# A change to a kernel

A Trainium2 kernel in raw Bass. Each change is traced through the code before it is run; then its result is given, and at the end why.

## The inputs

The reference program's inputs, by name, type and shape:

~~~text
x: float32 [12500, 96]
src: int32 [412500]
dst: int32 [412500]
edge_attr_4: float32 [412500, 4]
edge_weight1: float32 [412500, 1]
L0_gnn_W_l0: float32 [1, 96]
L0_gnn_b_l0: float32 [96]
L0_gnn_W_l1: float32 [96, 96]
L0_gnn_b_l1: float32 [96]
L0_gnn_W00: float32 [96, 96]
L0_gnn_b00: float32 [96]
L0_gnn_W01: float32 [96, 96]
L0_gnn_b01: float32 [96]
L0_gnn_W10: float32 [96, 96]
L0_gnn_b10: float32 [96]
L0_gnn_W11: float32 [96, 96]
L0_gnn_b11: float32 [96]
L1_gnn_W_node: float32 [96, 96]
L1_gnn_b_node: float32 [96]
L1_gnn_g_node: float32 [96]
L1_gnn_beta_node: float32 [96]
L1_gnn_W_edge: float32 [4, 96]
L1_gnn_b_edge: float32 [96]
L1_gnn_g_edge: float32 [96]
L1_gnn_beta_edge: float32 [96]
L1_gnn_W_msg: float32 [288, 96]
L1_gnn_b_msg: float32 [96]
L1_gnn_g_msg: float32 [96]
L1_gnn_beta_msg: float32 [96]
~~~

## The kernel

This version passes the check below. Parts that the changes do not touch are left out, as marked.

~~~python
from contextlib import ExitStack
import concourse.bass as bass
from concourse import mybir
F32 = mybir.dt.float32
BF16 = mybir.dt.bfloat16
I32 = mybir.dt.int32
ALU = mybir.AluOpType
ACT = mybir.ActivationFunctionType
AX_X = mybir.AxisListType.X
P = 128
T = 26
W = 112
R = 32
CH = 4
CHUNKS = [(t, min(CH, T - t)) for t in range(0, T, CH)]
NC_ = len(CHUNKS)
V = 4
U = 2
# ... lines 19 to 24 stand in the diff
UN = 10
EPS = 1e-5
def slabs_of(edges):
    return -(-edges // (T * P * V)) * V
def inner_steps(n, npad, slabs):
    halves, step = slabs // U, NODE_TILES * P
    steps = min((n * (halves - 1) // halves - P) // step, npad // step, halves - 1)
    return max(steps // (V // U) * (V // U), 0)
GROUPS = [(0, (NC_ + 1) // 2 - 1), *((c, c) for c in range((NC_ + 1) // 2, NC_))]
def group_tiles(g):
    first, last = GROUPS[g]
    return CHUNKS[first][0], sum(CHUNKS[last])
def need(eng, sem, count):
    if not isinstance(count, int) or count > 0:
        eng.wait_ge(sem, count)
def opening(k):
    return isinstance(k, int) and k == 0
# ... lines 42 to 46 left out
def phases(eng, iters, start, body):
    body(0, 0)
    for lo, hi, late in ((1, start, 0), (start, min(start + 1, iters), 1), (start + 1, iters, 2)):
# ... lines 50 to 55 stand in the diff
    def of(self, ins):
        ins.then_inc(self.sem, 1)
    def wait(self, eng, name, i):
        eng.wait_ge(self.sem, len(self.names) * i + self.names.index(name) + 1)
def staged(eng, iters, width, plan, ahead=None, start=None, side=()):
    parts = V // U
    half = width // parts
    def beside(k, late, q):
        h, at = q // half, q % half
        for place, stage in side:
            if late > 0 and place == at:
                stage((k - start) * parts + h)
            if (late > 1 or (late and h)) and place == at + half:
                stage((k - start) * parts + h - 1)
    def body(k, late):
        if ahead:
            ahead(k)
        for q in range(width):
            beside(k, late, q)
            for lag, stage in plan:
                if q >= lag:
                    stage(k, q - lag)
# ... lines 78 to 87 stand in the diff
def chunk(q):
    t0, nt = CHUNKS[q % NC_]
    return q // NC_, q % NC_, t0, nt
def gnn_kernel(nc, a, out):
    NPAD, C = a["x_rows"].shape
    N = a["nodes"]
    E = a["edges"]
    S = slabs_of(E)
    ITERS = S // V
    STEP = NODE_TILES * P
    STEPS = NPAD // STEP
    TILES = NPAD // P
# ... lines 100 to 102 left out
    KW = a["w_hid0"].shape[0]
    KE = a["w_hid1"].shape[0]
    HEADS = S * NC_
# ... lines 106 to 111 left out
    with ctx:
        def sb(name, shape, dt=F32, where=ctx):
            return where.enter_context(nc.sbuf_tensor(name, shape, dt))
        stage = [0]
        def pools(where, **banks):
            stage[0] += 1
            return {n: [where.enter_context(nc.psum_tensor(f"ps{stage[0]}_{n}{i}", [P, 512], F32)) for i in range(k)]
                    for n, k in banks.items()}
        class Sems(dict):
            def __init__(self, where, block):
                self.block = block
                where.callback(self.clear)
# ... lines 124 to 131 left out
        head_i = sb("head_i", [1, HEADS], I32)
# ... lines 133 to 135 left out
        ident = sb("ident", [P, P])
        node_row = sb("node_row", [P, P])
        first = sb("first", [P, TILES])
        ones = sb("ones", [P, P])
# ... lines 140 to 143 left out
        w_hid1 = sb("w_hid1", [KE + 1, C + R], BF16)
# ... lines 145 to 191 left out
            def go(ins):
                count[0] += 1
                ins.then_inc(sem, 1)
                return count[0]
# ... lines 196 to 310 left out
        def edge_pass(name, table, y=None, split_edges=False, stats=False, last=False):
            K = KE + 1 if last else KW
            HC = C + R if last else C
            M = C1 if last else C
            with ExitStack() as st:
                idx = early_idx
                got = early_got + [sb(f"{name}_got{j}", [P, T * C], F32, st) for j in range(EARLY, V)]
                AT = 64 if stats else 0
                row = [sb(f"{name}_row{r}", [AT + K, T * P], BF16, st) for r in range(U)]
                hid = [sb(f"{name}_hid{i}", [P, CH * P], F32, st) for i in range(2)]
# ... lines 321 to 327 stand in the diff
                    w_q = [sb(f"{name}_w_q{r}", [P, NC_ * C], F32, st) for r in range(U)]
                    sq = [sb(f"{name}_sq{i}", [P, CH * C], F32, st) for i in range(2)]
                    spread = sb("spread", [C, P], F32, st)
                    slab_sq = sb("slab_sq", [C, S], F32, st)
                    tot = sb("tot", [P, 2 * C], F32, st)
                    mom = sb("mom", [P, 2 * C], F32, st)
                    var = sb("var", [P, C], F32, st)
                    nf_in = sb("nf_in", [P, NODE_TILES * C], F32, st)
                    q_idx = sb(f"{name}_q_idx", [P, T], I32, st)
# ... lines 337 to 343 stand in the diff
                    xt = sb("xt", [C1, STEP], F32, st)
# ... lines 345 to 348 left out
                    nf = sb("nf", [P, NODE_TILES * C], F32, st)
# ... lines 350 to 366 left out
                if split_edges:
# ... lines 368 to 375 left out
                    hid_p = [sb(f"hid_p{i}", [KE, C], BF16, st) for i in range(3)]
                    hid_t = sb("hid_t", [KE, C], F32, st)
# ... lines 378 to 392 stand in the diff
                    s.update(early)
                block = st.enter_context(nc.Block())
                def left(k, q):
                    return Q * k + q - 1
                def turn(k, j):
                    return PAIRS * k + j // U
                def load_rows(sp, r, slab):
                    src, n = (ea_parts, 3 * D + 1) if last else (w_parts, 4)
                    at = bass.ds(slab * (T * P), T * P)
                    for i in range(3):
                        sp.dma_start(row[r][AT + i * n:AT + (i + 1) * n, :], src[:, at]).then_inc(s[f"row{r}"], 16)
                    if last:
                        sp.dma_start(row[r][KE:KE + 1, :], near[bass.ds(slab, 1), :]).then_inc(s[f"row{r}"], 16)
                    if stats:
                        for i in range(3):
                            n = 3 * D + 1
                            sp.dma_start(srow[r][i * n:(i + 1) * n, :], ea_parts[:, at]).then_inc(s[f"srow{r}"], 16)
                ROWS = 16 * (4 if last else 3)
# ... lines 411 to 451 stand in the diff
                    v.wait_ge(s["part0"], n + 1)
                    m3 = tiles_of(ps["pre"][b], nt, C)
                    v.scalar_tensor_tensor(out=m3, in0=m3, scalar=0.0, in1=part_of(q, 0, nt)[:, :, 0:C],
                                           op0=ALU.max, op1=ALU.subtract).then_inc(s["rem"], 1)
                def second_part(act, q, b, n):
                    nt = CHUNKS[q % NC_][1]
                    act.wait_ge(s["rem"], n + 1)
                    act.copy(part_of(q, 1, nt)[:, :, 0:C], tiles_of(ps["pre"][b], nt, C)).then_inc(s["part1"], 1)
                def third_part(v, q, b, n):
                    nt = CHUNKS[q % NC_][1]
# ... lines 462 to 474 stand in the diff
                    nt = CHUNKS[q % NC_][1]
# ... lines 476 to 488 stand in the diff
                        v.nop(nofuse=True)
                        v.bn_aggr(mv1[:], parts[:]).then_inc(s["flush"], 1)
                        v.wait_ge(s["flush"], slab + 1)
# ... lines 492 to 498 stand in the diff
                    nt = CHUNKS[q % NC_][1]
                    v.wait_ge(s["sq"], n + 1)
                    need(v, s["sumsq"], n)
# ... lines 502 to 508 stand in the diff
                        v.memset(x[:, 0:CH * C1], 1.0)
                        v.memset(x[:, CH * C1:3 * CH * C1], 0.0)
# ... lines 511 to 527 left out
                    if split_edges:
# ... lines 529 to 536 left out
                        for x, m, to in ((hid_f[0], pick[0], w_hid0[:]), (hid_f[1], pick[1], w_hid1[0:KE, 0:C])):
                            K = x.shape[0]
# ... lines 539 to 544 left out
                            go(v.scalar_tensor_tensor(out=to, in0=hid_p[2][0:K, :], scalar=m[:, 2:3], in1=hid_t[0:K, :],
                                                      op0=ALU.mult, op1=ALU.add))
                            done()
# ... lines 548 to 554 stand in the diff
                    v.sem_inc(s["step"], 1)
# ... lines 556 to 576 left out
                def norm_nodes(v):
                    go, done = chain(v, s["norm"])
                    for i in range(2):
                        go(v.tensor_tensor(tot[:, i * C:(i + 1) * C], acc[i][:, 0:C], acc[i][:, C:2 * C], ALU.add))
# ... lines 581 to 587 stand in the diff
                    go(v.tensor_tensor(var[:], mom[:, C:2 * C], var[:], ALU.subtract))
# ... lines 589 to 597 left out
                    go(v.tensor_tensor(node_b[:], gb_node[:, C:2 * C], var[:], ALU.subtract))
# ... lines 599 to 605 stand in the diff
                                              "nf0", "nf1", "acc0", "acc1")))
# ... lines 607 to 613 left out
                def load_features(sp, i):
                    sp.wait_ge(s["step"], i + 1)
# ... lines 616 to 618 left out
                def first_layer(i):
                    nc.tensor.wait_ge(s["step"], i + 1)
                    on_pe.of(nc.tensor.matmul(ps["node"][0][0:C, 0:STEP], w_conv[l][0][0:C, :], sums[0:C, node_cols(i)],
                                              start=True, stop=True))
                def second_cols(i):
                    on_act.wait(nc.tensor, "z", i)
                    on_pe.of(nc.tensor.matmul(ps["node"][0][0:C, 0:STEP], w_conv[l][1][0:C, :], z[0:C, :], start=True, stop=True))
# ... lines 626 to 628 left out
                        mm = nc.tensor.transpose(ps["node"][0][:, t * C:(t + 1) * C], cols[:, t * P:(t + 1) * P], ident[0:C, 0:C])
# ... lines 630 to 633 left out
                        mm = nc.tensor.matmul(ps["node"][0][:, t * C:(t + 1) * C], z[:, t * P:(t + 1) * P], w_conv[l][1][:],
                                              start=True, stop=True)
# ... lines 636 to 639 left out
                        mm = nc.tensor.transpose(ps["node"][0][0:C, t * P:(t + 1) * P], xs[:, t * C:(t + 1) * C], ident[:])
# ... lines 641 to 644 left out
                        mm = nc.tensor.matmul(ps["node"][0][:, t * 2 * C:(t + 1) * 2 * C], xt[:, t * P:(t + 1) * P],
                                              w_wide[:, 0:2 * C], start=True, stop=True)
                    on_pe.of(mm)
                def node_products(i):
                    on_act.wait(nc.tensor, "pq", i)
                    for t in range(NODE_TILES):
                        mm = nc.tensor.matmul(ps["node"][0][:, t * C:(t + 1) * C], xt[:, t * P:(t + 1) * P],
                                              w_wide[:, 2 * C:3 * C], start=True, stop=True)
# ... lines 653 to 693 left out
                    on_dve.of(nc.vector.tensor_copy(rows_out[:], ps["node"][0][:, 0:NODE_TILES * C]))
# ... lines 695 to 698 left out
                    on_dve.of(v.scalar_tensor_tensor(out=node_y(i), in0=ps["node"][0][:, 0:NODE_TILES * C], scalar=0.0,
                                                     in1=node_y(i), op0=ALU.max, op1=ALU.add))
# ... lines 701 to 724 left out
                        on_dve.of(v.tensor_scalar(nf[:, t * C:(t + 1) * C], ps["node"][0][:, t * C:(t + 1) * C],
                                                  0.0, is_node[:, bass.ds(i * NODE_TILES + t, 1)], ALU.max, ALU.mult))
# ... lines 727 to 732 left out
                def end_step(i):
                    v = nc.vector
                    on_dve.wait(v, "rows" if split_edges else "acc1", i)
                    v.sem_inc(s["step"], 1)
                def add_features(i):
# ... lines 738 to 741 left out
                    on_dve.wait(v, "scaled", i)
                    on_dve.of(v.tensor_tensor(node_y(i), node_y(i), nf_in[:], ALU.add))
                    on_dve.wait(v, "added", i)
                    v.sem_inc(s["step"], 1)
                def node_stages(eng):
# ... lines 747 to 758 stand in the diff
                    at = end_at(w) // P * C
# ... lines 760 to 847 left out
                            v.tensor_copy(rows_end[w][:, 0:WIDE], ps["pre"][w][:, 0:WIDE]).then_inc(s["e_rows"], 1)
# ... lines 849 to 854 left out
                        v.scalar_tensor_tensor(out=end_y(w), in0=ps["pre"][w][:, 0:WIDE], scalar=0.0, in1=end_y(w),
                                               op0=ALU.max, op1=ALU.add).then_inc(s["e_res"], 1)
# ... lines 857 to 927 left out
                def node_steps(eng, lo, summed):
# ... lines 929 to 937 left out
                    if eng is nc.tensor and not last:
                        for sem, count in summed:
                            eng.wait_ge(sem, count)
                        eng.nop(nofuse=True)
                    if stages and lo < STEPS:
                        with eng.Fori(lo, STEPS) as i:
# ... lines 944 to 952 stand in the diff
                            for g in range(len(GROUPS)):
                                t0, t1 = group_tiles(g)
                                sp.wait_ge(s[f"got{j}{g}"], 16 * (t1 - t0) * k)
                                sp.nop(nofuse=True)
                        load_idx(sp, j, k * V + j)
                    def next_idx(k, j, final):
# ... lines 959 to 961 left out
                        elif not final:
# ... lines 963 to 976 stand in the diff
                            load_piece(sp, k)
                            if opening(k):
# ... lines 979 to 1010 left out
                def split_piece(v, k):
# ... lines 1012 to 1015 left out
                    for i in range(3):
                        part = e_p[:, i * n:(i + 1) * n]
                        ins = v.tensor_copy(part, rest)
# ... lines 1019 to 1023 left out
                def gpsimd_windows(gp):
                    def body(k):
                        for j in range(V):
                            for g, (_, end) in enumerate(GROUPS):
                                if not opening(k):
                                    gp.wait_ge(s["add"], Q * (k - 1) + NC_ * j + end + 1)
# ... lines 1030 to 1033 left out
                                    continue
                                for t in range(*group_tiles(g)):
# ... lines 1036 to 1051 stand in the diff
                        need(pe, s["part2"], left(k, q))
                        if last:
                            pe.wait_ge(s["hot_t"], Q * k + q + 1)
                            if c == 0:
                                pe.wait_ge(s[f"qc{j % U}"], turn(k, j) + 1)
# ... lines 1057 to 1063 stand in the diff
                        if c == 0:
                            need(pe, s[f"win{r}"], turn(k, j))
# ... lines 1066 to 1108 stand in the diff
                        j, c, _, _ = chunk(q)
                        if c < NC_ - 1:
# ... lines 1111 to 1117 stand in the diff
                            v.tensor_reduce(slab_sum[:, bass.ds(k * V + j, 1)], turned[r][0:C, :], AX_X, ALU.add).then_inc(s["ssum"], 1)
# ... lines 1119 to 1127 stand in the diff
                        j, c, _, _ = chunk(q)
                        for g, (start, _) in enumerate(GROUPS):
# ... lines 1130 to 1135 stand in the diff
                        if c == 0:
                            r = j % U
                            v.wait_ge(s[f"q{r}"], 16 * NC_ * (turn(k, j) + 1))
# ... lines 1139 to 1154 stand in the diff
                def sync_general(sp):
                    if split_edges:
# ... lines 1157 to 1194 left out
                def tensor_general(pe):
                    def body(k):
                        pe.wait_ge(s["row0"], ROWS * (k + 1))
                        if stats:
# ... lines 1199 to 1207 stand in the diff
                                mm = pe.matmul(ps["pre"][0][:, t * C:(t + 1) * C], hid[0][0:C if last else C1, t * P:(t + 1) * P],
                                               (w_e1 if last else w_e0)[:], start=True, stop=True)
                            mm.then_inc(s["pre"], 1)
                            pe.wait_ge(s["part2"], n + 1)
                            pe.nop(nofuse=True)
# ... lines 1213 to 1219 stand in the diff
                def scalar_general(act):
                    if split_edges:
                        repeat(act, ITERS, lambda k: copy_piece(act, k))
# ... lines 1223 to 1232 stand in the diff
                    repeat(act, S, body)
                def vector_general(v):
                    if split_edges:
                        repeat(v, ITERS, lambda k: split_piece(v, k))
                    def body(k):
# ... lines 1238 to 1243 left out
                        for c, (t0, nt) in enumerate(CHUNKS):
                            n = k * NC_ + c
                            if last:
# ... lines 1247 to 1253 stand in the diff
                                if c == 0:
                                    v.wait_ge(s["qgot"], 16 * T * (k + 1))
                                at = got[0][:, t0 * C:(t0 + nt) * C]
                                v.tensor_tensor(at, at, got[1][:, t0 * C:(t0 + nt) * C], ALU.add).then_inc(s["qadd"], 1)
                                v.wait_ge(s["qadd"], 2 * n + 1)
# ... lines 1259 to 1264 stand in the diff
                            with v.Fori(0, NW) as w:
# ... lines 1266 to 1273 stand in the diff
                                at = sums[0:M, bass.ds(w * P, P)]
                                v.tensor_tensor(at, at, ps["win"][0][0:M, 0:P], ALU.add).then_inc(s["win0"], 1)
# ... lines 1276 to 1278 left out
                        v.drain().then_inc(s["slab"], 1)
                    repeat(v, S, body)
                    if last:
                        v.tensor_reduce(slab_sum[:, 0:1], sums[0:C, :], AX_X, ALU.add).then_inc(s["ssum"], 1)
                        v.wait_ge(s["ssum"], 1)
# ... lines 1284 to 1292 stand in the diff
                            eng.wait_ge(s["step"], STEPS + 1)
                            eng.wait_ge(s["n_out"], (16 if split_edges else 48) * STEPS + 1)
# ... lines 1295 to 1298 left out
                def _(sp):
# ... lines 1300 to 1315 left out
                def _(gp):
                    both(gp, gpsimd_windows, gpsimd_general)
                @block.tensor
                def _(pe):
                    if last:
                        pe.wait_ge(s["f_in"], 2)
# ... lines 1322 to 1328 stand in the diff
                    pe.nop(nofuse=True)
                    both(pe, tensor_windows, tensor_general)
                @block.scalar
                def _(act):
                    if split_edges:
                        act.wait_ge(s["wf"], 16)
                        for bank, at in cuts:
                            act.copy(bank, w_f[:, at]).then_inc(s["wx"], 1)
# ... lines 1337 to 1358 left out
                        v.tensor_copy(sumsq[:], squares).then_inc(s["summed"], 1)
# ... lines 1360 to 1375 left out
        def finish(y):
            BANK, BANKS, TURN = 5, 4, 10
# ... lines 1378 to 1440 left out
                            v.bn_stats(parts[:, t * 6:(t + 1) * 6], tile(t)).then_inc(s["st"], 1)
# ... lines 1442 to 1500 left out
def kernel(x, src, dst, edge_attr_4, edge_weight1, **w):
# ... lines 1502 to 1504 left out
    N, C = x.shape
    E = src.shape[0]
    S = slabs_of(E)
    EPAD = S * T * P
    NPAD = -(-N // (UN * NODE_TILES * P)) * UN * NODE_TILES * P
# ... lines 1510 to 1545 left out
        "node_row": np.tile(np.arange(P, dtype=f32), (P, 1)),
        "is_node": (np.arange(NPAD) < N).astype(f32).reshape(-1, P).T,
        "first": np.tile(np.arange(0, NPAD, P, dtype=f32), (P, 1)),
# ... lines 1549 to 1573 left out
~~~

## The check

Each version is built for the chip and then run in the instruction-level simulator with its race detector on. The run must end, and the outputs must be finite and agree with the reference within bounds. A version can fail by a data race, a semaphore race, a deadlock, NaN or inf, wrong values, a read of memory that it has not written, or a refusal by the build. The simulator fills memory that was never written with NaN and refuses most reads of bytes that still belong to an earlier tile.

## Change 1, to the kernel above

~~~diff
--- before.py
+++ after.py
@@ -19,6 +19,9 @@
 LEAD = 2
 EARLY = 2
 NB = 4
+AHEAD = 2
+SUMS = AHEAD + 3
+FOLDS = SUMS + 1
 Q = V * NC_
 QH = U * NC_
 NODE_TILES = 2
@@ -50,6 +53,18 @@
         if lo < hi:
             with eng.Fori(lo, hi) as k:
                 body(k, late)
+class Rounds:
+    def __init__(self, sem, rounds, step, first, places):
+        self.sem, self.rounds, self.step, self.first, self.places = sem, rounds, step, first, places
+        self.names, self.by_round = tuple(places), True
+    def of(self, ins):
+        if not self.by_round:
+            ins.then_inc(self.sem, 1)
+    def wait(self, eng, name, i):
+        if self.by_round:
+            eng.wait_ge(self.rounds, i * self.step + self.first + self.places[name] + 1)
+        else:
+            eng.wait_ge(self.sem, len(self.names) * i + self.names.index(name) + 1)
 class Marks:
     def __init__(self, sem, *names):
         self.sem, self.names = sem, names
@@ -78,10 +93,11 @@
                 elif not opening(k):
                     stage(k - 1, q - lag + width)
     phases(eng, iters, iters if start is None else start, body)
-    for place, stage in side:
-        if place >= half and start < iters:
-            stage((iters - start) * parts - 1)
-    for q in range(max(lag for lag, _ in plan)):
+    rounds = max(lag for lag, _ in plan)
+    for q in range(max([rounds, *(place - half + 1 for place, _ in side)])):
+        for place, stage in side:
+            if place == half + q and start < iters:
+                stage((iters - start) * parts - 1)
         for lag, stage in plan:
             if q < lag:
                 stage(iters - 1, width + q - lag)
@@ -321,7 +337,9 @@
                 msg = [sb(f"{name}_msg{i}", [P, CH * C], F32, st) for i in range(2)] if last else None
                 part = [sb(f"{name}_part{i}", [P, 3 * CH * C1], BF16, st) for i in range(NB)]
                 folded = sb(f"{name}_folded", [W, C1], F32, st)
-                hot = [sb(f"{name}_hot{i}", [P, CH * P], BF16, st) for i in range(2)]
+                hots = sb(f"{name}_hot", [P, NB * CH * W], BF16, st)
+                hot = [hots[:, i * CH * W:(i + 1) * CH * W] for i in range(NB)]
+                hot_wide = hots[:, 0:CH * P]
                 dst = sb(f"{name}_dst", [P, T], F32, st)
                 off = sb(f"{name}_off", [P, CH], F32, st)
                 if last:
@@ -337,7 +355,7 @@
                 WIDE, TW = 2 * NODE_TILES * C, 2 * NODE_TILES
                 if stats:
                     srow = [row[r][0:KE, :] for r in range(U)]
-                    feat = [sb(f"{name}_feat{i}", [C, CH * P], F32, st) for i in range(2)]
+                    feat = sb(f"{name}_feat", [C, CH * P], F32, st)
                     parts = sb(f"{name}_parts", [C, NC_ * 6], F32, st)
                     mv1 = sb(f"{name}_mv1", [C, 2], F32, st)
                     xs = sb("xs", [P, NODE_TILES * C], F32, st)
@@ -378,15 +396,16 @@
                     tail_f = sb("tail_f", [KE + 1, R], F32, st)
                     hid_loads = [(hid_f[0], a["w_hid0"]), (hid_f[1], a["w_hid1"]), (pick[0], a["pick0"]),
                                  (pick[1], a["pick1"]), (tail_f, a["tail"])]
-                ps = pools(st, hid=1, pre=2, win=2, own=1, **(dict(feat=1, node=1) if stats else dict(f=1, tot=1) if last else dict(node=1, e=1)))
+                ps = pools(st, hid=2, pre=2, win=2, **(dict(feat=1, node=1) if stats else dict(own=1, f=1) if last else dict(node=1, e=1)))
                 if split_edges:
                     pieces = -(-COLS // 512)
                     wide = -(-COLS // pieces)
                     cuts = [(x[:, 0:min(wide, COLS - c * wide)], slice(c * wide, min((c + 1) * wide, COLS)))
-                            for c, x in enumerate([*ps["hid"], *ps["pre"], *ps["win"], *ps["node"], *ps["own"]][:pieces])]
+                            for c, x in enumerate([*ps["hid"], *ps["pre"], *ps["win"], *ps["node"]][:pieces])]
                     assert len(cuts) == pieces and D * PIECE <= 512
-                iota = ps["own"][0][:, CH * C:CH * C + P]
-                squares = ps["own"][0][:, 0:CH * C]
+                iota = [x[:, CH * C:CH * C + P] for x in ((ps["own"] * 2) if last else ps["pre"])]
+                squares = ps["own"][0][:, 0:CH * C] if last else None
+                totals = ps["f"][0][:, C:3 * C] if last else None
                 turned = [x[:, 512 - W:512] for x in ps["win"]]
                 s = Sems(st, name)
                 if split_edges:
@@ -411,41 +430,37 @@
                 def load_idx(sp, j, slab):
                     load_slab_idx(sp, idx[j], slab, s[f"idx{j}"])
                 w_hid = w_hid1 if last else w_hid0_at if stats else w_hid0
-                def hidden(pe, r, q, n):
+                def hidden(pe, r, q, b, free):
                     t0, nt = CHUNKS[q % NC_]
-                    need(pe, s["rhid"], n)
+                    need(pe, s["rhid"], free)
                     if last:
-                        need(pe, s["hot_t"], n)
-                    pe.matmul(ps["hid"][0][0:HC, 0:nt * P], w_hid[:], row[r][AT:AT + K, t0 * P:(t0 + nt) * P],
-                              start=True, stop=True).then_inc(s["hid"], 1)
-                def features(pe, r, q, b, n, free):
+                        need(pe, s["hot_t"], free)
+                    return pe.matmul(ps["hid"][b][0:HC, 0:nt * P], w_hid[:], row[r][AT:AT + K, t0 * P:(t0 + nt) * P],
+                                     start=True, stop=True)
+                def features(pe, r, q, n):
                     t0, nt = CHUNKS[q % NC_]
                     need(pe, s["rf"], n)
-                    pe.matmul(ps["feat"][0][0:C, 0:nt * P], w_hid1[0:KE, 0:C], srow[r][:, t0 * P:(t0 + nt) * P],
-                              start=True, stop=True).then_inc(s["f"], 1)
-                def relu_hidden(act, q, b, n, free):
+                    return pe.matmul(ps["feat"][0][0:C, 0:nt * P], w_hid1[0:KE, 0:C], srow[r][:, t0 * P:(t0 + nt) * P],
+                                     start=True, stop=True)
+                def relu_hidden(act, q, b):
                     nt = CHUNKS[q % NC_][1]
-                    act.wait_ge(s["hid"], n + 1)
-                    need(act, s["pre"], free)
-                    act.activation(hid[b][0:C, 0:nt * P], ps["hid"][0][0:C, 0:nt * P], ACT.Relu).then_inc(s["rhid"], 1)
-                def relu_features(act, q, b, n, free):
+                    act.activation(hid[b][0:C, 0:nt * P], ps["hid"][b][0:C, 0:nt * P], ACT.Relu).then_inc(s["rhid"], 1)
+                def relu_features(act, q, n):
                     nt = CHUNKS[q % NC_][1]
-                    act.wait_ge(s["f"], n + 1)
-                    need(act, s["bn"], free)
-                    act.activation(feat[b][:, 0:nt * P], ps["feat"][0][0:C, 0:nt * P], ACT.Relu).then_inc(s["rf"], 1)
+                    need(act, s["bn"], n)
+                    act.activation(feat[:, 0:nt * P], ps["feat"][0][0:C, 0:nt * P], ACT.Relu).then_inc(s["rf"], 1)
                 def tiles_of(x, nt, stride):
                     return x[:, 0:nt * stride].rearrange("p (t c) -> p t c", c=stride)[:, :, 0:C]
                 def part_of(q, i, nt):
                     at = part[q % NB][:, i * CH * C1:i * CH * C1 + nt * C1]
                     return at.rearrange("p (t c) -> p t c", c=C1)
-                def relu_message(act, q, b, n, free, part_free):
+                def relu_message(act, q, b, n, free):
                     nt = CHUNKS[q % NC_][1]
                     m3 = tiles_of(ps["pre"][b], nt, C)
                     act.wait_ge(s["add"], n + 1)
                     if last:
                         need(act, s["sq"], free)
                         act.activation(tiles_of(msg[b], nt, C), m3, ACT.Relu).then_inc(s["msg"], 1)
-                    need(act, s["seg"], part_free)
                     act.activation(part_of(q, 0, nt)[:, :, 0:C], m3, ACT.Relu).then_inc(s["part0"], 1)
                 def subtract_first(v, q, b, n):
                     nt = CHUNKS[q % NC_][1]
@@ -462,13 +477,13 @@
                     v.wait_ge(s["part1"], n + 1)
                     v.tensor_tensor(part_of(q, 2, nt)[:, :, 0:C], tiles_of(ps["pre"][b], nt, C), part_of(q, 1, nt)[:, :, 0:C],
                                     ALU.subtract).then_inc(s["part2"], 1)
-                def sum_tile(pe, bank, hot_b, q, t, start, stop):
+                def sum_tile(pe, bank, q, t, start, stop):
                     parts = part[q % NB][:].rearrange("p (i x) -> p i x", i=3)[:, :, t * C1:t * C1 + M]
-                    return pe.matmul(bank[0:W, 0:3 * M].rearrange("p (i c) -> p i c", i=3), hot_b[:, t * W:(t + 1) * W], parts,
+                    return pe.matmul(bank[0:W, 0:3 * M].rearrange("p (i c) -> p i c", i=3), hot[q % NB][:, t * W:(t + 1) * W], parts,
                                      start=start, stop=stop)
-                def sum_columns(pe, bank, hot_b, q, t, start, stop):
+                def sum_columns(pe, bank, q, t, start, stop):
                     for i in range(3):
-                        mm = pe.matmul(bank[0:M, 0:P], part_of(q, i, CH)[:, t, 0:M], hot_b[:, t * P:(t + 1) * P],
+                        mm = pe.matmul(bank[0:M, 0:P], part_of(q, i, CH)[:, t, 0:M], hot_wide[:, t * P:(t + 1) * P],
                                        start=start and i == 0, stop=stop and i == 2)
                     return mm
                 def square_message(act, q, b, n, sq_free):
@@ -476,13 +491,13 @@
                     act.wait_ge(s["msg"], n + 1)
                     need(act, s["sumsq"], sq_free)
                     act.activation(tiles_of(sq[b], nt, C), tiles_of(msg[b], nt, C), ACT.Square).then_inc(s["sq"], 1)
-                def batch_statistics(v, slab, q, b, n):
+                def batch_statistics(v, slab, q, n):
                     nt = CHUNKS[q % NC_][1]
                     c = q % NC_
                     v.wait_ge(s["rf"], n + 1)
                     if c == 0:
                         need(v, s["flush"], slab)
-                    v.bn_stats(parts[:, c * 6:(c + 1) * 6], feat[b][:, 0:nt * P]).then_inc(s["bn"], 1)
+                    v.bn_stats(parts[:, c * 6:(c + 1) * 6], feat[:, 0:nt * P]).then_inc(s["bn"], 1)
                     if c == NC_ - 1:
                         v.wait_ge(s["bn"], n + 1)
                         need(v, s["keep"], slab)
@@ -492,7 +507,6 @@
                         v.tensor_copy(slab_mv[:, bass.ds(slab * 2, 2)], mv1[:]).then_inc(s["keep"], 1)
                 def add_gathered(v, j, q, b, n):
                     t0, nt = CHUNKS[q % NC_]
-                    v.wait_ge(s["pre"], n + 1)
                     at = ps["pre"][b][:, 0:nt * C]
                     v.tensor_tensor(at, at, got[j][:, t0 * C:(t0 + nt) * C], ALU.add).then_inc(s["add"], 1)
                 def add_squares(v, q, b, n):
@@ -502,7 +516,8 @@
                     v.tensor_tensor(squares[:, 0:nt * C], squares[:, 0:nt * C], sq[b][:, 0:nt * C], ALU.add).then_inc(s["sumsq"], 1)
                 def prepare(v):
                     if not split_edges:
-                        v.tensor_copy(iota, node_row[:])
+                        for x in iota[:1 if last else 2]:
+                            v.tensor_copy(x, node_row[:])
                     for i in range(2):
                         v.memset(hid[i][64:P, :], 1.0)
                     for x in part:
@@ -548,7 +563,8 @@
                         go(v.tensor_copy(w_hid1[:, C:C + R], tail_f[:]))
                         v.wait_ge(s["const"], 16 * len(consts))
                         v.wait_ge(s["wp2"], len(cuts))
-                        go(v.tensor_copy(iota, node_row[:]))
+                        for x in iota:
+                            go(v.tensor_copy(x, node_row[:]))
                         done()
                         v.wait_ge(s["cols"], 16)
                     v.drain().then_inc(s["init"], 1)
@@ -581,7 +597,7 @@
                     done()
                     v.drain().then_inc(s["t_in"], 1)
                     v.wait_ge(s["t_pe"], 1)
-                    go(v.tensor_scalar(mom[:], ps["tot"][0][:, 0:2 * C], 1.0 / N, None, ALU.mult))
+                    go(v.tensor_scalar(mom[:], totals, 1.0 / N, None, ALU.mult))
                     done()
                     go(v.tensor_tensor(var[:], mom[:, 0:C], mom[:, 0:C], ALU.mult))
                     done()
@@ -599,7 +615,8 @@
                     done()
                 START = max(1, ITERS - STEPS // PAIRS) if last else FIRST
                 l = 1 if stats else 0
-                on_pe = Marks(s["n_pe"], *(("a", "b", "turn") if split_edges else ("a", "b", "turn", "pq", "nf")))
+                on_pe = Rounds(s["n_pe"], s["round"], QH, START * Q,
+                               dict(a=7, b=9, turn=11) if split_edges else dict(a=7, b=9, turn=13, pq=15, nf=QH + 3))
                 on_act = Marks(s["n_act"], *(("z", "cols", "sums") if split_edges else ("z", "clear", "root", "y", "xt", "pq", "sq")))
                 on_dve = Marks(s["n_dve"], *(("rows",) if split_edges else ("scaled", "added") if last else
                                              ("y", "stat0", "stat1", "aggr0", "aggr1", "recip", "shift", "x0", "x1",
@@ -747,12 +764,12 @@
                     if last:
                         return [(3, add_features)] if eng is nc.vector else []
                     if split_edges:
-                        return {nc.tensor: [(4, first_layer), (6, second_cols), (8, turn_cols)],
-                                nc.scalar: [(5, relu_z), (7, relu_cols), (10, store_h1)],
-                                nc.vector: [(9, copy_rows), (13, end_step)]}[eng]
-                    return {nc.tensor: [(4, first_layer), (6, second_rows), (10, turn_x2), (12, message_products), (QH, node_products)],
-                            nc.scalar: [(5, relu_z), (5, clear_sums), (8, root_y), (11, copy_x2), (13, store_pq), (QH + 2, square_nf)],
-                            nc.vector: [(7, residual), (9, layer_norm), (QH + 1, relu_nf), (QH + 3, add_nf), (QH + 3, end_step)]}[eng]
+                        return {nc.tensor: [(7, first_layer), (9, second_cols), (11, turn_cols)],
+                                nc.scalar: [(8, relu_z), (10, relu_cols), (13, store_h1)],
+                                nc.vector: [(12, copy_rows), (16, end_step)]}[eng]
+                    return {nc.tensor: [(7, first_layer), (9, second_rows), (13, turn_x2), (15, message_products), (QH + 3, node_products)],
+                            nc.scalar: [(8, relu_z), (8, clear_sums), (11, root_y), (14, copy_x2), (16, store_pq), (QH + 5, square_nf)],
+                            nc.vector: [(10, residual), (12, layer_norm), (QH + 4, relu_nf), (QH + 6, add_nf), (QH + 6, end_step)]}[eng]
                 def end_at(w):
                     return NPAD - (END - 2 * w) * STEP
                 def end_y(w):
@@ -944,9 +961,9 @@
                             for _, stage in stages:
                                 stage(i)
                 def sync_windows(sp):
-                    def free(sem, k, j):
+                    def free(lag, k, j):
                         if not opening(k) or j >= U:
-                            sp.wait_ge(s[sem], Q * k + NC_ * (j - U + 1))
+                            sp.wait_ge(s["round"], Q * k + NC_ * (j - U + 1) + lag)
                             sp.nop(nofuse=True)
                     def slab_idx(k, j):
                         if not opening(k):
@@ -963,14 +980,14 @@
                             slab_idx(k + 1, j + LEAD - V)
                     def slab_rows(k, j):
                         r = j % U
-                        free("hid", k, j)
-                        if stats:
-                            free("f", k, j)
+                        free(0, k, j)
                         load_rows(sp, r, k * V + j)
                         if last:
-                            free("pre", k, j)
-                            for c in range(NC_):
-                                h = sp.value_load(head_i[0:1, bass.ds((k * V + j) * NC_ + c, 1)], min_val=0, max_val=N - R)
+                            free(AHEAD, k, j)
+                            _, near_heads = nc.values_load_multi_w_load_instructions(
+                                head_i[0:1, bass.ds((k * V + j) * NC_, NC_)], engines=(mybir.EngineType.SP,), min_val=0, max_val=N - R,
+                                skip_runtime_bounds_check_because="the preparation clamps head_i")
+                            for c, h in enumerate(near_heads):
                                 sp.dma_start(w_q[r][C:C + R, c * C:(c + 1) * C], q_rows[bass.ds(h, R), :]).then_inc(s[f"q{r}"], 16)
                     def body(k, late, final=False):
                         if split_edges:
@@ -1036,16 +1053,20 @@
                                     gather(gp, table, got[j], idx[j], t, s[f"got{j}{g}"])
                     repeat(gp, ITERS, body)
                 def tensor_windows(pe):
+                    def final(k):
+                        return isinstance(k, int) and k == ITERS - 1
                     def hidden_rows(k, q):
                         j, c, _, _ = chunk(q)
                         r = j % U
                         if c == 0:
                             pe.wait_ge(s[f"row{r}"], ROWS * (turn(k, j) + 1))
-                        hidden(pe, r, q, Q * k + q)
+                        mm = hidden(pe, r, q, q % 2, left(k, q))
                         if stats:
                             if c == 0:
                                 pe.wait_ge(s[f"srow{r}"], 48 * (turn(k, j) + 1))
-                            features(pe, r, q, q % 2, Q * k + q, left(k, q))
+                            mm = features(pe, r, q, Q * k + q)
+                        if opening(k) and q < AHEAD:
+                            mm.then_inc(s["round"], 1)
                     def pre(k, q):
                         j, c, t0, nt = chunk(q)
                         pe.wait_ge(s["rhid"], Q * k + q + 1)
@@ -1057,7 +1078,7 @@
                         for t in range(nt):
                             mm = pe.matmul(ps["pre"][q % 2][:, t * C:(t + 1) * C], hid[q % 2][0:P if last else C1, t * P:(t + 1) * P],
                                            w_q[j % U][:, c * C:(c + 1) * C] if last else w_e0[:], start=True, stop=True)
-                        mm.then_inc(s["pre"], 1)
+                        mm.then_inc(s["round"], 1)
                     def segment(k, q):
                         j, c, t0, nt = chunk(q)
                         r = j % U
@@ -1066,43 +1087,47 @@
                         pe.wait_ge(s["part2"], Q * k + q + 1)
                         pe.wait_ge(s["hot"], Q * k + q + 1)
                         for t in range(nt):
-                            mm = sum_tile(pe, ps["win"][r], hot[q % 2], q, t, t0 + t == 0, t0 + t == T - 1)
-                        mm.then_inc(s["seg"], 1)
+                            mm = sum_tile(pe, ps["win"][r], q, t, t0 + t == 0, t0 + t == T - 1)
+                        if final(k) and q >= Q - (SUMS - AHEAD):
+                            mm.then_inc(s["round"], 1)
                     def turn_window(k, q):
                         j, c, _, _ = chunk(q)
                         if c == NC_ - 1:
                             pe.wait_ge(s["wsum"], k * V + j + 1)
-                            pe.transpose(turned[j % U][0:M, :], folded[:, 0:M], ident[0:W, 0:W]).then_inc(s["turned"], 1)
+                            mm = pe.transpose(turned[j % U][0:M, :], folded[:, 0:M], ident[0:W, 0:W])
+                            if final(k) and q == Q - 1:
+                                mm.then_inc(s["round"], 1)
                     def summed(i):
                         for r in range(U):
                             pe.wait_ge(s[f"win{r}"], i + START * PAIRS)
-                    staged(pe, ITERS, Q, [(0, hidden_rows), (1, pre), (4, turn_window), (3, segment)],
-                           start=START, side=([] if last else [(4, summed)]) + node_stages(pe))
+                    staged(pe, ITERS, Q, [(SUMS, segment), (0, hidden_rows), (FOLDS, turn_window), (AHEAD, pre)],
+                           start=START, side=([] if last else [(7, summed)]) + node_stages(pe))
                 def scalar_windows(act):
-                    plan = [(0, lambda k, q: relu_hidden(act, q, q % 2, Q * k + q, left(k, q)))]
-                    if stats:
-                        plan += [(0, lambda k, q: relu_features(act, q, q % 2, Q * k + q, left(k, q)))]
+                    def hidden_cols(k, q):
+                        act.wait_ge(s["round"], Q * k + q + 1)
+                        relu_hidden(act, q, q % 2)
+                        if stats:
+                            relu_features(act, q, Q * k + q)
                     def message(k, q):
-                        part_free = Q * k + q - NB + 1
-                        relu_message(act, q, q % 2, Q * k + q, left(k, q), part_free)
-                    plan += [(2, lambda k, q: second_part(act, q, q % 2, Q * k + q)), (1, message)]
+                        relu_message(act, q, q % 2, Q * k + q, left(k, q))
+                    plan = [(0, hidden_cols), (AHEAD, message), (AHEAD, lambda k, q: second_part(act, q, q % 2, Q * k + q))]
                     if last:
-                        plan += [(1, lambda k, q: square_message(act, q, q % 2, Q * k + q, left(k, q)))]
+                        plan += [(AHEAD, lambda k, q: square_message(act, q, q % 2, Q * k + q, left(k, q)))]
                     staged(act, ITERS, Q, plan, ahead=(lambda k: copy_piece(act, k)) if split_edges else None,
                            start=START, side=node_stages(act))
                 def vector_windows(v):
+                    def rounds(k, q):
+                        return Q * k + q + 1
                     def near_rows(k, q):
                         nt = chunk(q)[3]
-                        v.wait_ge(s["hid"], Q * k + q + 1)
-                        need(v, s["pre"], left(k, q))
-                        v.tensor_scalar(hid[q % 2][C:C + R, 0:nt * P], ps["hid"][0][C:C + R, 0:nt * P],
+                        v.wait_ge(s["round"], rounds(k, q))
+                        v.tensor_scalar(hid[q % 2][C:C + R, 0:nt * P], ps["hid"][q % 2][C:C + R, 0:nt * P],
                                         0.0, None, ALU.is_equal).then_inc(s["hot_t"], 1)
                     def fold_window(k, q):
                         j, c, _, _ = chunk(q)
                         if c == NC_ - 1:
                             bank = ps["win"][j % U]
-                            v.wait_ge(s["seg"], Q * k + q + 1)
-                            need(v, s["turned"], k * V + j)
+                            v.wait_ge(s["round"], rounds(k, q + SUMS))
                             v.tensor_reduce(folded[:, 0:M], bank[0:W, 0:3 * M].rearrange("p (i c) -> p c i", i=3), AX_X,
                                             ALU.add).then_inc(s["wsum"], 1)
                     def add_window(k, q):
@@ -1111,7 +1136,7 @@
                             return
                         b = v.value_load(base_i[0:1, bass.ds(k * V + j, 1)], min_val=0, max_val=N - W)
                         r = j % U
-                        v.wait_ge(s["turned"], k * V + j + 1)
+                        v.wait_ge(s["round"], rounds(k, q + FOLDS))
                         need(v, s[f"win{1 - r}"], turn(k, j) + r)
                         at = sums[0:M, bass.ds(b, W)]
                         if last:
@@ -1119,9 +1144,9 @@
                         v.tensor_tensor(at, at, turned[r][0:M, :], ALU.add).then_inc(s[f"win{r}"], 1)
                     def one_hot(k, q):
                         j, _, t0, nt = chunk(q)
-                        need(v, s["seg"], left(k, q))
-                        v.tensor_tensor(hot[q % 2][:, 0:nt * W].rearrange("p (t w) -> p t w", w=W),
-                                        iota[:, 0:W].unsqueeze(1).to_broadcast([P, nt, W]),
+                        v.wait_ge(s["round"], rounds(k, q + AHEAD))
+                        v.tensor_tensor(hot[q % NB][:, 0:nt * W].rearrange("p (t w) -> p t w", w=W),
+                                        iota[q % 2][:, 0:W].unsqueeze(1).to_broadcast([P, nt, W]),
                                         rel[:, bass.ds((k * V + j) * T + t0, nt)].unsqueeze(2).to_broadcast([P, nt, W]),
                                         ALU.is_equal).then_inc(s["hot"], 1)
                     def add_rows(k, q):
@@ -1130,6 +1155,7 @@
                             if c == start:
                                 t0, t1 = group_tiles(g)
                                 v.wait_ge(s[f"got{j}{g}"], 16 * (t1 - t0) * (k + 1))
+                        v.wait_ge(s["round"], rounds(k, q + AHEAD))
                         add_gathered(v, j, q, q % 2, Q * k + q)
                     def add_constants(k, q):
                         j, c, _, _ = chunk(q)
@@ -1139,16 +1165,14 @@
                             at = w_q[r][C:C + R, :].rearrange("p (k c) -> p k c", c=C)
                             v.tensor_tensor(at, at, ps["f"][0][C:C + R, 0:C].unsqueeze(1).to_broadcast([R, NC_, C]),
                                             ALU.add).then_inc(s[f"qc{r}"], 1)
-                    plan = [(3, lambda k, q: third_part(v, q, q % 2, Q * k + q)),
-                            (4, fold_window), (2, one_hot)]
+                    plan = [(0, near_rows)] if last else []
+                    plan += [(AHEAD, one_hot), (AHEAD, add_rows), (SUMS, fold_window),
+                             (AHEAD, lambda k, q: subtract_first(v, q, q % 2, Q * k + q))]
+                    if stats:
+                        plan += [(0, lambda k, q: batch_statistics(v, k * V + chunk(q)[0], q, Q * k + q))]
+                    plan += [(AHEAD, lambda k, q: third_part(v, q, q % 2, Q * k + q)), (FOLDS, add_window)]
                     if last:
-                        plan += [(0, near_rows)]
-                    plan += [(2, lambda k, q: subtract_first(v, q, q % 2, Q * k + q))]
-                    if stats:
-                        plan += [(0, lambda k, q: batch_statistics(v, k * V + chunk(q)[0], q, q % 2, Q * k + q))]
-                    plan += [(1, add_rows), (4, add_window)]
-                    if last:
-                        plan += [(0, add_constants), (2, lambda k, q: add_squares(v, q, q % 2, Q * k + q))]
+                        plan += [(0, add_constants), (AHEAD, lambda k, q: add_squares(v, q, q % 2, Q * k + q))]
                     staged(v, ITERS, Q, plan, ahead=(lambda k: split_piece(v, k)) if split_edges else None,
                            start=START, side=node_stages(v))
                 NW = TILES
@@ -1199,9 +1223,9 @@
                             pe.wait_ge(s["srow0"], 48 * (k + 1))
                         for c, (t0, nt) in enumerate(CHUNKS):
                             n = k * NC_ + c
-                            hidden(pe, 0, c, n)
+                            hidden(pe, 0, c, 0, n).then_inc(s["hid"], 1)
                             if stats:
-                                features(pe, 0, c, 0, n, n)
+                                features(pe, 0, c, n).then_inc(s["f"], 1)
                             pe.wait_ge(s["rhid"], n + 1)
                             need(pe, s["part2"], n)
                             for t in range(nt):
@@ -1213,7 +1237,7 @@
                             with pe.Fori(0, NW) as w:
                                 pe.wait_ge(s["hot"], n * NW + w + 1)
                                 for t in range(nt):
-                                    mm = sum_columns(pe, ps["win"][0], hot[0], c, t, t == 0, t == nt - 1)
+                                    mm = sum_columns(pe, ps["win"][0], c, t, t == 0, t == nt - 1)
                                 mm.then_inc(s["win1"], 1)
                             pe.drain().then_inc(s["seg"], 1)
                     repeat(pe, S, body)
@@ -1223,10 +1247,14 @@
                     def body(k):
                         for c in range(NC_):
                             n = k * NC_ + c
-                            relu_hidden(act, c, 0, n, n)
+                            act.wait_ge(s["hid"], n + 1)
+                            need(act, s["pre"], n)
+                            relu_hidden(act, c, 0)
                             if stats:
-                                relu_features(act, c, 0, n, n)
-                            relu_message(act, c, 0, n, n, n)
+                                act.wait_ge(s["f"], n + 1)
+                                relu_features(act, c, n)
+                            need(act, s["seg"], n)
+                            relu_message(act, c, 0, n, n)
                             second_part(act, c, 0, n)
                             if last:
                                 square_message(act, c, 0, n, n)
@@ -1247,7 +1275,7 @@
                                 v.wait_ge(s["hid"], n + 1)
                                 v.sem_inc(s["hot_t"], 1)
                             if stats:
-                                batch_statistics(v, k, c, 0, n)
+                                batch_statistics(v, k, c, n)
                             if c == 0:
                                 v.wait_ge(s["ggot"], 16 * T * (k + 1))
                             if last:
@@ -1259,6 +1287,7 @@
                                 at3 = at.rearrange("p (t c) -> p t c", c=C)
                                 v.tensor_tensor(at3, at3, c_all[:].unsqueeze(1).to_broadcast([P, nt, C]), ALU.add).then_inc(s["qadd"], 1)
                                 v.wait_ge(s["qadd"], 2 * n + 2)
+                            v.wait_ge(s["pre"], n + 1)
                             add_gathered(v, 0, c, 0, n)
                             subtract_first(v, c, 0, n)
                             third_part(v, c, 0, n)
@@ -1266,8 +1295,8 @@
                                 v.tensor_scalar(off[:, 0:nt], dst[:, t0:t0 + nt], first[:, bass.ds(w, 1)], None,
                                                 ALU.subtract).then_inc(s["off"], 1)
                                 v.wait_ge(s["off"], n * NW + w + 1)
-                                v.tensor_tensor(hot[0][:, 0:nt * P].rearrange("p (t w) -> p t w", w=P),
-                                                iota.unsqueeze(1).to_broadcast([P, nt, P]),
+                                v.tensor_tensor(hot_wide[:, 0:nt * P].rearrange("p (t w) -> p t w", w=P),
+                                                iota[0].unsqueeze(1).to_broadcast([P, nt, P]),
                                                 off[:, 0:nt].unsqueeze(2).to_broadcast([P, nt, P]),
                                                 ALU.is_equal).then_inc(s["hot"], 1)
                                 v.wait_ge(s["win1"], n * NW + w + 1)
@@ -1284,9 +1313,11 @@
                 def both(eng, windows, general):
                     flag = eng.value_load(fits[:], min_val=0, max_val=1)
                     with eng.If(flag == 1):
+                        on_pe.by_round = True
                         windows(eng)
                         end_steps(eng)
                     with eng.Else():
+                        on_pe.by_round = False
                         general(eng)
                         node_steps(eng, 0, [(s["slab"], S)])
                         if not last and eng is nc.sync:
@@ -1322,7 +1353,7 @@
                         pe.matmul(ps["f"][0][:, 0:C], spread[:], w_msg_e[:], start=True, stop=False)
                         pe.matmul(ps["f"][0][:, 0:C], ones[0:1, :], b_msg[:], start=False, stop=True).then_inc(s["f_pe"], 1)
                         pe.wait_ge(s["t_in"], 1)
-                        pe.matmul(ps["tot"][0][:, 0:2 * C], ones[:], tot[:], start=True, stop=True).then_inc(s["t_pe"], 1)
+                        pe.matmul(totals, ones[:], tot[:], start=True, stop=True).then_inc(s["t_pe"], 1)
                     pe.wait_ge(s["init"], 1)
                     if stats:
                         pe.wait_ge(s["whid"], 16)
~~~

### Trace

1. The hunks in order.
 - Constants AHEAD=2, SUMS=5 and FOLDS=6.
 - Class `Rounds`, and the tail of `staged`.
 - `hots` of four slots, plus a `hot_wide` view; `feat` single.
 - Pools: `hid` two banks; `own` only in the last pass, and `tot` folded into `f`. `iota` moves into the `pre` banks, except in the last pass.
 - Helpers lose their waits on `hid`, `f`, `pre` and `seg`. `prepare` and the split setup write `iota`; `totals` is read by `mom`.
 - `on_pe` becomes round-based, and node places shift.
 - SP waits on `round`, and head loads are batched.
 - PE, ACT and DVE plans change. General paths take explicit waits, `both` sets `by_round`, and the totals matmul moves.

2. Bank count. Stats pass: 2+2+2+1+1=8. Last: 2+2+2+1+1=8. Split: 2+2+2+1+1=8. The split cuts list has 2+2+2+1=7 banks, and the old one had 1+2+2+1+1=7. The eight banks suffice. `hots` is 4·4·112·2=3584 bytes per partition against 2048, a growth of 1536; the stats pass gives back one `feat` of 2048. The full space sum cannot be formed.

3. What does `round` count? T=26 and CH=4 give NC_=7, Q=28, QH=14. PE order at place p is segment(p-5), hidden(p), turn(p-6), pre(p-2). Places 0 and 1 increment in `hidden_rows` through `opening(k) and q < AHEAD`; from place 2 `pre` increments. After place p of trip k the value is 28k+p+1. In trip 1, place 0 runs pre(0,26), giving 29, as required.
 - Epilogue: places 28 and 29 run pre(26), pre(27). Places 30, 31, 32 run segments 25, 26, 27, which satisfy `q >= Q - (SUMS - AHEAD)`=25. Place 33 is turn(27). Each adds one, and the last value is Q+6 past the earlier trips.
 - With ITERS=1, the body reaches only segment 22, so no double increment occurs.

4. Can a DVE wait exceed that? `fold_window` at q=27 waits rounds(32)=33, met by segment 27. `add_window` at q=27 waits rounds(33)=34, met by the transpose. Both are reachable.

5. Is there a cycle? At place p PE needs part2≥p-4 for segment(p-5), rhid≥p-1 for hidden(p), rf≥p for features, wsum from fold(p-6), and part2≥p-3 for pre(p-2). Those come from DVE place p-3, ACT place p-2, ACT place p-1, DVE place p-1 and DVE place p-2. ACT and DVE at p need round p+1. Within place p, ACT does hidden(p), then message(p-2) on `add`; DVE does one_hot, add, fold, then subtract on part0. `second_part` waits for `rem`, `batch_statistics(p)` waits for rf from the ACT stage already passed, and third_part waits for part1. ACT relu_features(p) needs bn≥p, from DVE place p-1. The waits always point backwards.

6. Buffers of two slots. hidden(q) writes bank q%2 after rhid≥q-1, so relu(q-2) has read it; in the last pass hot_t≥q-1 covers `near_rows`. ACT writes SBUF `hid[q%2]` after round q+1, and that value comes from pre(q-2), its previous reader. The Trainium skill's tensor page says matmuls complete in program order, so this increment also covers hidden(q) and features(q). The dropped waits are covered.

7. Four-slot buffers. one_hot(q) overwrites `hot[q%4]`, last read by segment(q-4) at place q+1; its wait is the end of place q+2. `part` is written by ACT after `add`, which follows the same round wait on DVE. Slot q is rewritten at place q+6 and read at q+5. Since 28 is a multiple of 4, slots continue across trips. That closes both.

8. Does `iota` in `pre` collide? The skill's PSUM page forbids two engines in one bank and quadrant. one_hot(q) waits rounds(q+2), which is pre(q) complete. PE's next write to that bank, pre(q+2), needs part2≥q+1; third_part(q) follows one_hot(q) on DVE. ACT enters the bank only after add(q), and its earlier second_part(q-2) was waited for by third_part(q-2). Do start flags erase iota? They clear only bits, and the columns CH*C onwards are not written by `pre`. End steps use 0:WIDE=4C, which equals CH*C columns. No overlap.

9. The last pass uses `own` for both iota and squares, both reached by DVE in the loop. `totals` takes columns C:3C of `f`; its start=True keeps data 0:C for add_constants. PE writes it after `t_in`, raised by a DVE drain, and DVE reads after `t_pe`. No reader from another engine appears in the printed lines.

10. Window bank and folded. segment c==0 needs `win{r}` at turn(k,j), so the prior add is done. fold(q) follows segment(q). The next fold comes at place q+12, after the transpose at q+6, so losing `turned` leaves `folded` guarded by the round wait.

11. Node stages. `Rounds.wait` is 14i+28·START+place+1, exactly the value after that PE place. PE places 7,9,13,15,17 match the dictionary; split has 7,9,11. ACT and DVE consumers are one place or more later. PE first_layer of the next i is at 21, while end_step is at 20 and relu_nf at 18, with `step` waited. `summed` at 7 waits for add_window done at DVE place 5. For the last i, nf's place is Q+3, its wait Q+4 relative to the earlier trips; PE issues it before segment(26), whose increment gives Q+4. pq at 15 falls at q=1, where pre(27) gives Q+2. DVE's tail range is 7, so add_nf at place half+6 is issued. These counts meet.

12. SP. `free(0)` for j=2,k=0 waits 7: hidden(6) sits in place 6, whose end is 7. `free(AHEAD)` waits 9: pre(6) is at place 8, ending 9. For k=1,j=0 the wait is 21, which covers slab 2's last hidden(20). add_constants at place 14 waits for a DMA that needs only 9. The batched load reads 7 entries of `head_i`; its clamp is in unprinted code, and no printed line contradicts it.

13. General path. The new waits on hid, f, pre and seg restore each removed one. DVE's `iota[0]` read ends before `hot` is raised, and PE waits for that before its next `pre`. `hot_wide` has 512 of 1792 columns. In split setup iota is written after `wp2` reaches len(cuts); lines using the cuts earlier are left out.

14. Weighing: the riskiest new access is one_hot reading iota in a `pre` bank, closed by `rounds(k, q + AHEAD)` before it and the `part2` wait before pre(q+2). The round counts also meet in the epilogue. No fault follows from the printed lines; the remaining doubt is unprinted users of the removed banks and semaphores. The forecast is a pass.

Verdict before the run: it passes the check (chance of passing: 77 in 100).

### Result

The version passed the check. It also gave the right result on a Trainium2 chip.

## Why change 1 passed

A near version failed with a data race:

~~~text
PsumBankConflict: PSUM bank conflict (core 0): Activation READ(ps2_pre0) and the earlier DVE READ(ps2_pre0) both use PSUM bank 2, partitions 0-31, and nothing orders them: the earlier instruction is DVE instruction #84 and engine Activation is only synchronized with DVE instructions through #83.
Prior Instruction I-5367 : DVE TensorTensor wait:S[conv0_round]>=3 out=[dt.bfloat16@conv0_hot_set:[[1792, 128], [1, 448]]] in=[dt.float32@ps2_pre0_set+384:[[512, 128], [0, 4], [1, 112]], dt.float32@rel_set:[[3224, 128], [1, 4], [0, 112]]] op=AluOpType.is_equal  update:S[conv0_hot]++1
[cut]
~~~

From that version to this one:

~~~diff
--- before.py
+++ after.py
@@ -1167,5 +1167,5 @@
                                             ALU.add).then_inc(s[f"qc{r}"], 1)
                     plan = [(0, near_rows)] if last else []
-                    plan += [(AHEAD, add_rows), (AHEAD, one_hot), (SUMS, fold_window),
+                    plan += [(AHEAD, one_hot), (AHEAD, add_rows), (SUMS, fold_window),
                              (AHEAD, lambda k, q: subtract_first(v, q, q % 2, Q * k + q))]
                     if stats:
~~~

The delicate place is `iota`, which outside the last pass now lies in the two `pre` banks. DVE's `one_hot` reads `iota[q % 2]` from the bank that ACT's `relu_message` reads for the same chunk. The skill page on PSUM says any two engines on one bank and quadrant collide, reads against reads included.

ACT's only gate there is `act.wait_ge(s["add"], n + 1)`, raised by `add_gathered`. The plan `[(AHEAD, one_hot), (AHEAD, add_rows), ...]` issues `one_hot` before the add on DVE's in-order queue, so the `add` count also covers the `iota` read. Later, `third_part(q)` waits for `part1`, so ACT has left that bank before DVE reaches `one_hot(q+2)`.

The near version lists `add_rows` first. Its message names a DVE `is_equal` TensorTensor reading `ps2_pre0_set+384` with `conv0_round]>=3`, which is `rounds(0, 0 + AHEAD)`: `one_hot` of a first chunk. ACT was synchronized only through DVE #83, likely the add, and the read was #84. `rounds(k, q + AHEAD)` stood in both versions and did not help. PE's `pre(q+2)` is held by `part2`, raised after both DVE reads.

The trace in hindsight. The forecast was right, but the deciding order was only half argued. Step 8 says "ACT enters the bank only after add(q)", and step 5 gives the DVE order "one_hot, add, fold"; the two together close the risk, yet no step joins them.

Step 14 is false in "closed by `rounds(k, q + AHEAD)` before it and the `part2` wait before pre(q+2)". Those order PE against DVE. ACT against DVE rests here on `one_hot` ahead of the `add` increment; the near version had both waits and raced.

The recounted values 29, 33, 34, 7, 9, 21 and Q+4 hold. Steps 12 and 13 rested partly on left-out lines (the `head_i` clamp, the uses of the cuts). The pass in simulator and on chip settles them for the runs made.

To carry over. When a constant moves into a PSUM bank that another engine also reads, check that its read comes after a wait that shows that engine has left the bank, and no later than the instruction whose semaphore next admits that engine, since two reads of one bank and quadrant also collide.
